# A change to a kernel

A Trainium2 kernel in raw Bass. Each change is traced through the code before it is run; then its result is given, and at the end why.

## The inputs

From the reference program:

~~~python
kernel_name = 'mk_seq_postln_d1_jaxref_r4_702da6'
_drawn_inputs = setup_inputs
def setup_inputs(seed: int=0):
    np.random.seed(seed)
    _w = jnp.asarray
    def _L0_attn_setup():
        import jax, jax.numpy as jnp
        import numpy as np
        B, T, D = (4, 512, 256)
        def ste_sign(x):
            return jax.lax.stop_gradient(jnp.sign(x) - x) + x
        key = jax.random.key(seed)
        kx, kq, kk, kv = jax.random.split(key, 4)
        return {'x': jax.random.normal(kx, (B, T, D), dtype=jnp.float32), 'bv_q': jax.random.normal(kq, (D,), dtype=jnp.float32) * 0.02, 'bv_k': jax.random.normal(kk, (D,), dtype=jnp.float32) * 0.02, 'bv_v': jax.random.normal(kv, (D,), dtype=jnp.float32) * 0.02}
    _L0_attn_in = _L0_attn_setup()
    def _L0_ffn_setup():
        import math
        import jax, jax.numpy as jnp
        import numpy as np
        CAPACITY_FACTOR = 1.25
        key = jax.random.key(seed)
        ks = jax.random.split(key, 5)
        B, S, H, F, E = (4, 1024, 256, 256, 32)
        scale_in = 1.0 / math.sqrt(H)
        scale_mid = 1.0 / math.sqrt(F)
        return {'x': jax.random.normal(ks[0], (B, S, H), dtype=jnp.float32), 'w_router': jax.random.normal(ks[1], (H, E), dtype=jnp.float32) * scale_in, 'w_gate': jax.random.normal(ks[2], (E, H, F), dtype=jnp.float32) * scale_in, 'w_up': jax.random.normal(ks[3], (E, H, F), dtype=jnp.float32) * scale_in, 'w_down': jax.random.normal(ks[4], (E, F, H), dtype=jnp.float32) * scale_mid}
    _L0_ffn_in = _L0_ffn_setup()
    _d = {'L0_attn_x': _L0_attn_in['x'], 'L0_attn_bv_q': _L0_attn_in['bv_q'], 'L0_attn_bv_k': _L0_attn_in['bv_k'], 'L0_attn_bv_v': _L0_attn_in['bv_v'], 'L0_ffn_w_router': _L0_ffn_in['w_router'], 'L0_ffn_w_gate': _L0_ffn_in['w_gate'], 'L0_ffn_w_up': _L0_ffn_in['w_up'], 'L0_ffn_w_down': _L0_ffn_in['w_down']}
    _x0 = _d['L0_attn_x']
    _d['L0_attn_x'] = jax.random.normal(jax.random.fold_in(jax.random.key(seed), 1), (4, 2048, 256), dtype=_x0.dtype)
    del _x0
    return _d
def setup_inputs(seed=0):
    import zlib
    import numpy as np
    out = dict(_drawn_inputs(seed))
    spreads = {}
    factors = {}
    for name, (base, spread) in spreads.items():
        noise = np.random.default_rng([zlib.crc32(name.encode()), seed]).standard_normal(out[name].shape)
        drawn = base * np.exp(spread * noise) if base else spread * noise
        out[name] = jnp.asarray(drawn.astype(out[name].dtype))
    for name, factor in factors.items():
        out[name] = (out[name] * factor).astype(out[name].dtype)
    return out
~~~

## The kernel

This version passes the check below. Parts that the changes do not touch are left out, as marked.

~~~python
from contextlib import ExitStack
import numpy as np
import concourse.bass as bass
from concourse import mybir
ALU = mybir.AluOpType
ACT = mybir.ActivationFunctionType
AX_X = mybir.AxisListType.X
F32 = mybir.dt.float32
F32R = mybir.dt.float32r
BF16 = mybir.dt.bfloat16
U32 = mybir.dt.uint32
P = 128
EPS = 1e-5
MASKED = -30000.0
SKIP = 65536.0
NOBODY = 1 << 20
GT = 4
GQ = GT * P
RING = 4
SUM = {0: (2, 3, 4, 4), 1: (10, 11, 12, 12), 2: (22, 23, 24, 24),
       3: (38, 39, 40, 40)}
STATS = {3: 1, 0: 6, 1: 15, 2: 26}
NORM = {3: (3, 4), 0: (13, 13), 1: (21, 21), 2: (29, 29)}
TURN = {3: 4, 0: 13, 1: 21, 2: 29}
COPY = {3: 6, 0: 15, 1: 23, 2: 31}
ROUTE = {3: 6, 0: 15, 1: 23, 2: 31}
PICK = {3: 8, 0: 17, 1: 25, 2: 33}
COUNT = {3: 9, 0: 18, 1: 26, 2: 34}
EXPS = {3: 9, 0: 18, 1: 26, 2: 34}
PLACE = {3: 11, 0: 20, 1: 28, 2: 36}
GATE = {3: (14, 16), 0: (19, 22), 1: (27, 30), 2: (35, 37)}
ALONE = {3: (7, 8, 10, 10), 0: (16, 17, 18, 19), 1: (24, 25, 26, 27), 2: (32, 34, 36, 38)}
AHEAD = (0, 1)
SIGN = {2: 5, 3: 13, 0: 28, 1: 33}
PREP = {2: 6, 3: 15, 0: 31, 1: 34}
QUERY = {2: 7, 3: 16, 0: 32, 1: 37}
KEY = {1: (4, 5), 2: (11, 12), 3: (19, 20), 0: (35, 37)}
VHIGH = {2: 10, 3: 24, 0: 33, 1: 36}
def kernel_body(nc, x, bv_q, bv_k, bv_v, w_router, w_gate, w_up, w_down, out):
    B, T, D = x.shape
    E, _, F = w_gate.shape
    NT = B * T // P
    NG = T // GQ
    DC, FC = D // P, F // P
    N_TOK = B * T
    CAP = -(-5 * N_TOK // (4 * E))
    ROW = D + 2
    CT = -(-CAP // P)
    CFULL = CAP // P
    CREST = CAP - CFULL * P
    SLOTS = E * CAP
    ZR = 2
    assert NG == 4 and DC == 2 and FC == 2 and NT == 64 and CREST > 0 and E == 32
    STEPS = [(g, j) for g in range(NG) for j in range(GT * g + GT)]
    OFF = [0, 4, 12, 24]
    NS = len(STEPS)
    END = [OFF[g] + GT * g + GT for g in range(NG)]
    U = 4
    assert (E - 4) % U == 0
    out_rows = out.rearrange("b t d -> (b t) d")
    buf = nc.dram_tensor("expert_rows", [SLOTS, ROW], F32)
    buf_rows = buf.ap()
    with ExitStack() as ctx:
        def sb(name, shape, dt):
            return ctx.enter_context(nc.sbuf_tensor(name, shape, dt))
        def sem(name):
            return ctx.enter_context(nc.semaphore(name))
        ps = ctx.enter_context(nc.psum_tensor("ps", [P, 8, 512], F32))
# ... lines 69 to 74 left out
        tok = sb("tok", [P, GT], U32)
        mhalf = sb("mhalf", [P, GT], F32)
        mone = sb("mone", [P, GT], F32)
        bvec = sb("bvec", [P, 2, DC], F32)
        bsgn = sb("bsgn", [P, 2, DC], F32)
        bv_row = sb("bv_row", [P, D], F32)
        qk_sgn = sb("qk_sgn", [P, DC], F32)
        w_r = sb("w_r", [P, DC, E], F32)
        spare = sb("spare", [P, 1], F32)
        xall = sb("xall", [P, NT, D], F32)
        v_hl = sb("v_hl", [P, 2, T // P, D], F32R)
        sgn = sb("sgn", [P, GT, D], BF16)
        q_t = sb("q_t", [P, DC, T], BF16)
        k_t = sb("k_t", [P, DC, T], BF16)
        a_ring = sb("a_ring", [P, RING, GQ], F32)
        hl_ring = sb("hl_ring", [P, 2, RING, GQ], F32R)
        res_even = sb("res", [P, GT, D], F32)
        stats = sb("stats", [P, 2, GT, 6], F32)
        mv = sb("mv", [P, GT, 2], F32)
        small = sb("small", [P, 8, GT], F32)
        xrow = sb("xrow", [P, 2, GT, ROW], F32)
        alone = sb("alone", [P, 2, GT, D], F32)
        x1_t = sb("x1_t", [P, DC, GQ], F32)
        lg = sb("lg", [P, GT, E], F32)
        top = sb("top", [P, GT, 8], F32)
        topi = sb("topi", [P, GT, 8], U32)
        topf = sb("topf", [P, GT], F32)
        hot = sb("hot", [P, GT, E], BF16)
        below = sb("below", [P, GT, E], F32)
        sg = sb("sg", [P, 2, GT, E], F32)
        quot = sb("quot", [P, GT, E], F32)
        pm = sb("pm", [P, GT, E], F32)
# ... lines 107 to 113 left out
        XN = DC * CAP
# ... lines 115 to 117 left out
        HN = FC * CAP
# ... lines 119 to 122 left out
        RO = CT * ROW
        res_odd = xs[:, :, :, :].rearrange("p s t w -> p (s t w)")[:, RO:RO + GT * D]\
            .rearrange("p (i d) -> p i d", d=D)
        res = (res_even, res_odd)
        z = sb("z", [P, 2, CT, D], F32)
        v_f32 = z[:, :, :, :].rearrange("p a t d -> p (a t) d")[:, 0:GT, :]
# ... lines 129 to 155 left out
        stats_step = sem("stats_step")
        mv_ready = sem("mv_ready")
        rstd_step = sem("rstd_step")
        x1_ready = sem("x1_ready")
        x1_turned = sem("x1_turned")
        x1t_ready = sem("x1t_ready")
# ... lines 162 to 173 left out
        tok_step = sem("tok_step")
        alone_ready = sem("alone_ready")
        alone_out = [sem(f"alone_out{i}") for i in range(2)]
        scattered = [sem(f"scattered{i}") for i in range(2)]
        raw_in = [sem(f"raw_in{i}") for i in range(U)]
        xs_in = [sem(f"xs_in{i}") for i in range(U)]
# ... lines 180 to 194 left out
        ids_half = sem("ids_half")
        ids_ready = sem("ids_ready")
        os_ready = sem("os_ready")
        os_out = [sem(f"os_out{i}") for i in range(2)]
        def atleast(eng, s, value, settle=False):
            if isinstance(value, int) and value <= 0:
                return
            if settle and not isinstance(value, int):
                value = eng.to_reg(value)
                eng.wait_ge(consts, 10)
            eng.wait_ge(s, value)
        block = ctx.enter_context(nc.Block())
        RN = 6
        M0, M1 = 6, 7
        def cols(k):
            g, j = STEPS[k]
            return g, j, max(0, j - GT * g) * P
        @block.sync
        def _(sp):
            def load_x(b, q):
                src = x[b, q * GQ:(q + 1) * GQ, :].rearrange("(i p) d -> p i d", p=P)
                sp.dma_start(xall[:, bass.ds(b * (T // P) + GT * q, GT), :], src).then_inc(x_in[q], 16)
            load_x(0, 0)
            for n, v in enumerate((bv_q, bv_k)):
                sp.dma_start(bvec[:, n, :], v.rearrange("(c p) -> p c", p=P),
# ... lines 220 to 228 left out
            def store_alone(G, par):
                atleast(sp, alone_ready, (G + 1) * GT)
                dst = out_rows[bass.ds(G * GQ, GQ), :].rearrange("(i p) d -> p i d", p=P)
                sp.dma_start(dst, alone[:, par, :, :]).then_inc(alone_out[par], 16)
# ... lines 233 to 238 left out
            def load_raw(e, s):
                for n, w in enumerate((w_gate, w_up, w_down)):
                    sp.dma_start(raw[:, s, 2 * n:2 * n + 2, :],
                                 w[e].rearrange("(c p) f -> p c f", p=P)).then_inc(raw_in[s], 16)
            def load_xs(e, s):
                rows = buf_rows[bass.ds(e * CAP, CAP), :]
                sp.dma_start(xs[:, s, 0:CFULL, :],
                             rows[0:CFULL * P, :].rearrange("(i p) w -> p i w", p=P)).then_inc(xs_in[s], 16)
                sp.dma_start(xs[0:CREST, s, CFULL, :], rows[CFULL * P:CAP, :]).then_inc(xs_in[s], 16)
# ... lines 248 to 253 left out
            for par in range(2):
                sp.wait_ge(scattered[par], 16 * GT * B * NG // 2)
            for e in range(U):
                load_xs(e, e)
# ... lines 258 to 270 left out
        def _(pool):
# ... lines 272 to 280 left out
            g_.memset(onesb[:, :], 1.0).then_inc(consts, 1)
            g_.memset(mhalf[:, :], -0.5).then_inc(consts, 1)
            g_.memset(mone[:, :], -1.0).then_inc(consts, 1)
            g_.memset(spare[:, :], 0.0).then_inc(consts, 1)
            pool.wait_ge(consts_step, 4)
            for m in (ident, identb):
                g_.affine_select(out=m[:, :], in_=m[:, :], compare_op=ALU.not_equal, fill=1.0, base=0,
                                 pattern=[[-1, P]], channel_multiplier=1).then_inc(consts, 1)
            g_.affine_select(out=tri[:, :], in_=tri[:, :], compare_op=ALU.is_ge, fill=0.0, base=0,
                             pattern=[[1, P]], channel_multiplier=-1).then_inc(consts, 1)
            g_.affine_select(out=maskb[:, :], in_=maskb[:, :], compare_op=ALU.is_ge, fill=MASKED, base=0,
                             pattern=[[1, P]], channel_multiplier=-1).then_inc(consts, 1)
            g_.iota(iota_e[:, :, :], pattern=[[0, GT], [1, E]], base=0, channel_multiplier=0,
                    allow_small_or_imprecise_dtypes=True).then_inc(consts, 1)
            g_.iota(tok[:, :], pattern=[[P, GT]], base=0, channel_multiplier=1,
                    allow_small_or_imprecise_dtypes=True).then_inc(consts, 1)
            def values_signed(b, q):
                atleast(pool, x_in[q], (b + 1) * 16, settle=True)
                atleast(pool, v_ready, b * NG + q, settle=True)
                g_.tensor_tensor(v_f32, xall[:, bass.ds(b * (T // P) + GT * q, GT), :],
                                 bv_row[:, :].unsqueeze(1).broadcast_to([P, GT, D]), ALU.mult).then_inc(vs_ready, 1)
            def values_low(b, q):
                sl = slice(GT * q, GT * q + GT)
                atleast(pool, vh_ready, b * NG + q + 1, settle=True)
                g_.tensor_tensor(v_hl[:, 1, sl, :], v_f32, v_hl[:, 0, sl, :].bitcast(F32), ALU.subtract)\
                    .then_inc(v_ready, 1)
            def rstd(G, par):
                atleast(pool, mv_ready, (G + 1) * GT, settle=True)
                atleast(pool, alone_ready, G * GT, settle=True)
                base = G * RN
                atleast(pool, x1_ready, G * GT, settle=True)
                var = mv[:, :, 1]
                g_.tensor_scalar(small[:, 0, :], var, EPS, None, ALU.add).then_inc(rstd_step, 1)
                atleast(pool, rstd_step, base + 1, settle=True)
                g_.tensor_tensor(small[:, 1, :], small[:, 0, :], mhalf[:, :], ALU.pow).then_inc(rstd_step, 1)
                atleast(pool, rstd_step, base + 2, settle=True)
                g_.tensor_tensor(small[:, 2, :], var, small[:, 1, :], ALU.mult).then_inc(rstd_step, 1)
                atleast(pool, rstd_step, base + 3, settle=True)
                g_.tensor_tensor(small[:, 3, :], small[:, 2, :], small[:, 1, :], ALU.mult).then_inc(rstd_step, 1)
                atleast(pool, rstd_step, base + 4, settle=True)
                g_.tensor_scalar(small[:, 4, :], small[:, 3, :], EPS / 4, None, ALU.add).then_inc(rstd_step, 1)
                atleast(pool, rstd_step, base + 5, settle=True)
                g_.tensor_tensor(small[:, 5, :], small[:, 4, :], mhalf[:, :], ALU.pow).then_inc(rstd_step, 1)
            def rows_numbered(G, half, par):
                atleast(pool, scattered[par], half * 16 * GT, settle=True)
                g_.tensor_copy(xrow[:, par, :, D + 1].bitcast(U32), tok[:, :]).then_inc(tok_step, 1)
                atleast(pool, tok_step, G * 2 + 1, settle=True)
                g_.tensor_scalar(tok[:, :], tok[:, :], float(GQ), None, ALU.add).then_inc(tok_step, 1)
                atleast(pool, tok_step, G * 2 + 2, settle=True)
            def scatter(G, par):
                atleast(pool, gate_ready, G + 1, settle=True)
                atleast(pool, slot_ready, G + 1, settle=True)
                for i in range(GT):
                    g_.indirect_dma_start(
                        out=buf_rows, out_offset=bass.IndirectOffsetOnAxis(ap=slot[:, par, i:i + 1], axis=0),
                        in_=xrow[:, par, i, :], in_offset=None, bounds_check=SLOTS - 1,
                        oob_is_err=False).then_inc(scattered[par], 16)
            def batch(b, first, last):
                n = b * NG
                if not first:
                    rstd(n - 1, 1)
                    rows_numbered(n - 1, 2 * b - 1, 1)
                rstd(n, 0)
                values_signed(b, 2)
                values_low(b, 2)
                rows_numbered(n, 2 * b, 0)
                if not first:
                    scatter(n - 1, 1)
                rstd(n + 1, 1)
                values_signed(b, 3)
                if first:
                    pool.wait_ge(zero_out, 16 * (SLOTS // (P * ZR)))
                rows_numbered(n + 1, 2 * b, 1)
                scatter(n, 0)
                rstd(n + 2, 0)
                values_low(b, 3)
                if not last:
                    values_signed(b + 1, 0)
                rows_numbered(n + 2, 2 * b + 1, 0)
                scatter(n + 1, 1)
                if not last:
                    values_low(b + 1, 0)
                    values_signed(b + 1, 1)
                scatter(n + 2, 0)
                if not last:
                    values_low(b + 1, 1)
# ... lines 367 to 377 left out
            def numbers(R, n):
                e, p = R * U + n, n % 2
                atleast(pool, xs_in[n % U], 32 * (R + n // U + 1), settle=True)
                if n // 2 > 1 or not isinstance(R, int) or R > 0:
                    atleast(pool, os_out[p], 16 * CT * (R * (U // 2) + n // 2 - 1), settle=True)
                for t, rows in ((slice(0, CFULL), P), (slice(CFULL, CT), CREST)):
                    g_.tensor_copy(ids[0:rows, n % U, t], xs[0:rows, n % U, t, D + 1].bitcast(U32))\
                        .then_inc(ids_half, 1)
                atleast(pool, ids_half, 2 * e + 2, settle=True)
                pool.sem_inc(ids_ready, 1)
            def second_rstd(R, n):
                e, p = R * U + n, n % 2
                atleast(pool, zmv_ready, (e + 1) * CT, settle=True)
                g_.tensor_scalar(zrs[:, p, 0, :], zmv[:, p, :, 1], EPS / 4, None, ALU.add).then_inc(zr_step, 1)
                g_.tensor_tensor(zrs[:, p, 3, :], zmv[:, p, :, 0], mone[:, 0:CT], ALU.mult).then_inc(zr_step, 1)
                atleast(pool, zr_step, 3 * e + 2, settle=True)
                g_.tensor_tensor(zrs[:, p, 1, :], zrs[:, p, 0, :], mhalf[:, 0:CT], ALU.pow)\
                    .then_inc(zr_step, 1)
                atleast(pool, zr_step, 3 * e + 3, settle=True)
                g_.tensor_tensor(zrs[:, p, 2, :], zrs[:, p, 3, :], zrs[:, p, 1, :], ALU.mult)\
                    .then_inc(zrs_ready, 1)
            def store(R, n, tiles=range(CT)):
                e, p = R * U + n, n % 2
                atleast(pool, ids_ready, e + 1, settle=True)
                for t in tiles:
                    atleast(pool, os_ready, e * CT + t + 1, settle=True)
                    rows = P if t < CFULL else CREST
                    g_.indirect_dma_start(
                        out=out_rows, out_offset=bass.IndirectOffsetOnAxis(ap=ids[0:rows, n % U, t:t + 1], axis=0),
                        in_=o_s[0:rows, p, t, :], in_offset=None, bounds_check=N_TOK - 1,
                        oob_is_err=False).then_inc(os_out[p], 16)
# ... lines 409 to 411 left out
            for par in range(2):
                pool.wait_ge(alone_out[par], 16 * B * NG // 2)
            def turn(R, n):
                if n >= 3:
                    store(R, n - 3, range(1))
                if n >= 2:
                    second_rstd(R, n - 2)
                numbers(R, n)
                if n >= 3:
                    store(R, n - 3, range(1, CT))
            turn(0, 0)
            turn(0, 1)
            turn(0, 2)
            with pool.Fori(0, (E - 4) // U) as R:
                for n in range(3, 3 + U):
                    turn(R, n)
            RL = (E - 4) // U
            turn(RL, 3)
            store(RL, 1, range(1))
            second_rstd(RL, 2)
# ... lines 432 to 439 left out
        def _(act):
            s_ = nc.scalar
            act.wait_ge(consts, 10)
            s_.activation(spare[:, :], spare[:, :], ACT.Sigmoid).then_inc(table_ready, 1)
            act.wait_ge(small_in, 64)
            s_.activation(bsgn[:, :, :], bvec[:, :, :], ACT.Sign).then_inc(bsgn_ready, 1)
            s_.activation(bv_row[:, :], bv_row[:, :], ACT.Sign).then_inc(bsgn_ready, 1)
            act.wait_ge(bsgn_ready, 2)
            def signs(b, q):
                act.wait_ge(x_in[q], (b + 1) * 16)
                atleast(act, sgn_turned, b * NG + q)
                s_.activation(sgn[:, :, :], xall[:, bass.ds(b * (T // P) + GT * q, GT), :], ACT.Sign)\
                    .then_inc(sgn_ready, 1)
            def values_high(b, q):
                act.wait_ge(vs_ready, b * NG + q + 1)
                atleast(act, pv_done, (b - 1) * NS + OFF[3] + GT * q + GT)
                s_.activation(v_hl[:, 0, GT * q:GT * q + GT, :], v_f32, ACT.Copy).then_inc(vh_ready, 1)
            def keys(b, q, c):
                n = b * NG + q
                act.wait_ge(qt_ready, n + 1)
                s_.activation(k_t[:, c, q * GQ:(q + 1) * GQ], q_t[:, c, q * GQ:(q + 1) * GQ], ACT.Copy,
                              scale=qk_sgn[:, c:c + 1]).then_inc(kt_ready, 1)
            def weights(b, k):
                g, j, lo = cols(k)
                n = b * NS + k
                act.wait_ge(scores_ready, n + 1)
                atleast(act, al_ready, n - RING + 1)
                atleast(act, pv_done, n - RING + 1)
                r = k % RING
                s_.activation(a_ring[:, r, lo:GQ], ps[:, k % 2, lo:GQ], ACT.Sigmoid, scale=0.25)\
                    .then_inc(a_ready, 1)
                s_.activation(hl_ring[:, 0, r, lo:GQ], ps[:, k % 2, lo:GQ], ACT.Sigmoid, scale=0.25)\
                    .then_inc(ah_ready, 1)
            def copy_x1t(G):
                act.wait_ge(x1_turned, G + 1)
                atleast(act, logits_done, G)
                for c in range(DC):
                    s_.activation(x1_t[:, c, :], ps[:, M0 + c, :], ACT.Copy).then_inc(x1t_ready, 1)
            def rows_alone(G, half, par, tiles=range(GT)):
                act.wait_ge(rstd_step, (G + 1) * RN)
                act.wait_ge(x1_ready, (G + 1) * GT)
                atleast(act, alone_out[par], half * 16)
                for i in tiles:
                    s_.activation(alone[:, par, i, :], xrow[:, par, i, 0:D], ACT.Copy,
                                  scale=small[:, 5, i:i + 1]).then_inc(alone_ready, 1)
            def gates(G):
                act.wait_ge(below_ready, G + 1)
                atleast(act, gate_ready, G)
                s_.activation(sg[:, 0, :, :], below[:, :, :], ACT.Sigmoid).then_inc(sg_ready, 1)
                s_.activation(sg[:, 1, :, :], below[:, :, :], ACT.Sigmoid, scale=-1.0).then_inc(sg_ready, 1)
            def high_weights(R, n):
                e, s, p = R * U + n, n % U, n % 2
                act.wait_ge(raw_in[s], 48 * (R + n // U + 1))
                atleast(act, gu_done, FC * (e - 1))
                atleast(act, wl_ready, e - 1)
                s_.activation(w_h[:, p, :, :], raw[:, s, 0:4, :], ACT.Copy).then_inc(wh_ready, 1)
            def batch(b, first, last):
                for k in range(NS):
                    weights(b, k)
                    for g in (3, 0, 1, 2):
                        if g == 3 and first:
                            continue
                        bb = b - 1 if g == 3 else b
                        if k == COPY[g]:
                            copy_x1t(bb * NG + g)
                        if k == EXPS[g]:
                            gates(bb * NG + g)
                        for i in range(GT):
                            if k == ALONE[g][i]:
                                rows_alone(bb * NG + g, 2 * b + {3: -1, 0: 0, 1: 0, 2: 1}[g], g % 2, range(i, i + 1))
                    if first and k == 3:
                        values_high(0, 1)
                    for q in range(NG):
                        for c in range(DC):
                            if k == KEY[q][c] and not (q == 0 and last):
                                keys(b + 1 if q == 0 else b, q, c)
                        if q in AHEAD and last:
                            continue
                        bb = b + 1 if q in AHEAD else b
                        if k == SIGN[q]:
                            signs(bb, q)
                        if k == VHIGH[q]:
                            values_high(bb, q)
                    if last and k in (NS - 4, NS - 2):
                        act.wait_ge(pv_done, (B - 1) * NS + OFF[3] + 2 * GT)
                        high_weights(0, (k - NS + 4) // 2)
            signs(0, 0)
            signs(0, 1)
            act.wait_ge(qksgn_ready, 1)
            for c in range(DC):
                keys(0, 0, c)
            values_high(0, 0)
            batch(0, True, False)
            with act.Fori(1, B - 1) as b:
                batch(b, False, False)
            batch(B - 1, False, True)
            copy_x1t(B * NG - 1)
            gates(B * NG - 1)
            rows_alone(B * NG - 1, 2 * B - 1, 1)
            act.wait_ge(table_ready, 1)
            s_.activation(spare[:, :], spare[:, :], ACT.Silu).then_inc(table_ready, 1)
            def high_x(R, n):
                e, p = R * U + n, n % 2
                act.wait_ge(xs_turned, e + 1)
                atleast(act, gu_done, FC * (e - 1))
                atleast(act, xl_ready, e - 1)
                s_.activation(x_h[:, p, :, :], ps[:, 0:DC, 0:CAP], ACT.Copy).then_inc(xh_ready, 1)
            def silu(R, n, f):
                e = R * U + n
                act.wait_ge(gu_done, FC * e + f + 1)
                atleast(act, h_ready, FC * (e - 1) + f + 1)
                s_.activation(act_s[:, f, :], ps[:, 2 + 2 * f, 0:CAP], ACT.Silu).then_inc(silu_ready, 1)
            def second_norm(R, n):
                e, p = R * U + n, n % 2
                act.wait_ge(zrs_ready, e + 1)
                atleast(act, os_out[p], 16 * CT * (R * (U // 2) + n // 2))
                for t in range(CT):
                    rows = P if t < CFULL else CREST
                    s_.activation(o_s[0:rows, p, t, :], z[0:rows, p, t, :], ACT.Identity,
                                  bias=zrs[0:rows, p, 2, t:t + 1], scale=zrs[0:rows, p, 1, t:t + 1])\
                        .then_inc(os_ready, 1)
            def turn(R, n, ahead=True):
                if ahead and n >= 1:
                    high_weights(R, n + 1)
                silu(R, n, 0)
                if ahead:
                    high_x(R, n + 1)
                if n >= 2:
                    second_norm(R, n - 2)
                silu(R, n, 1)
            for par in range(2):
                act.wait_ge(alone_out[par], 16 * B * NG // 2)
            high_x(0, 0)
            turn(0, 0)
            turn(0, 1)
            with act.Fori(0, (E - 4) // U) as R:
                for n in range(2, 2 + U):
                    turn(R, n)
            RL = (E - 4) // U
            turn(RL, 2)
            turn(RL, 3, ahead=False)
            second_norm(RL, 2)
            second_norm(RL, 3)
        @block.tensor
        def _(pe):
            mm = nc.tensor.matmul
            def keep_warm(n, bank=0, moving=q_t[:, 0, 0:GQ]):
                for _ in range(n):
                    mm(ps[:, bank, 0:moving.shape[-1]], onesb[:, :], moving, start=True, stop=True)
# ... lines 589 to 622 left out
            def turn_signs(b, q):
                n = b * NG + q
                pe.wait_ge(sgn_ready, n + 1)
                o = ps[:, M1, :].bitcast(BF16).rearrange("p (c t) -> p c t", c=DC)
                for c in range(DC):
                    for i in range(GT):
                        last = nc.tensor.transpose(o[:, c, i * P:(i + 1) * P], sgn[:, i, c * P:(c + 1) * P],
                                                   identb[:, :])
                last.then_inc(sgn_turned, 1)
            def turn_x1(G, par):
                for i in range(GT):
                    pe.wait_ge(x1_ready, G * GT + i + 1)
                    for c in range(DC):
                        last = nc.tensor.transpose(ps[:, M0 + c, i * P:(i + 1) * P],
                                                   xrow[:, par, i, c * P:(c + 1) * P], ident[:, :])
                last.then_inc(x1_turned, 1)
            def router(G):
                pe.wait_ge(x1t_ready, DC * (G + 1))
                for i in range(GT):
                    for c in range(DC):
                        last = mm(ps[:, M0, i * E:(i + 1) * E], x1_t[:, c, i * P:(i + 1) * P], w_r[:, c, :],
                                  start=(c == 0), stop=(c == DC - 1))
                last.then_inc(logits_done, 1)
            def counts(G):
                pe.wait_ge(hot_ready, G + 1)
                pe.wait_ge(seen_ready, G + 1)
                for i in range(GT):
                    o = ps[:, M0, i * E:(i + 1) * E]
                    mm(o, tri[:, :], hot[:, i, :], start=True, stop=False)
                    for h in range(i):
                        mm(o, onesb[:, :], hot[:, h, :], start=False, stop=False)
                    last = mm(o, onesb[:, :], seen[:, :], start=False, stop=True)
                last.then_inc(counts_done, 1)
            def batch(b, first, last):
                for k in range(NS):
                    if k + 2 < NS:
                        scores(b, k + 2)
                    elif not last:
                        scores(b + 1, k + 2 - NS)
                    values(b, k)
                    for g in (3, 0, 1, 2):
                        if g == 3 and first:
                            continue
                        G = (b - 1 if g == 3 else b) * NG + g
                        if k == TURN[g]:
                            prepared = b * NG + 2 + sum(PREP[q] < k for q in (2, 3, 0, 1))
                            if last:
                                prepared = min(prepared, B * NG)
                            atleast(pe, pos_read, G)
                            pe.wait_ge(qt_ready, prepared)
                            turn_x1(G, g % 2)
                        if k == ROUTE[g]:
                            router(G)
                        if k == COUNT[g]:
                            counts(G)
                    for q in range(NG):
                        if k == PREP[q] and not (q in AHEAD and last):
                            bb = b + 1 if q in AHEAD else b
                            atleast(pe, qt_ready, bb * NG + q)
                            turn_signs(bb, q)
# ... lines 683 to 696 left out
            G = B * NG - 1
# ... lines 698 to 705 left out
            def turn_x(R, n):
                e, s = R * U + n, n % U
                pe.wait_ge(xs_in[s], 32 * (R + n // U + 1))
                atleast(pe, xh_ready, e)
                atleast(pe, xl_ready, e)
                for c in range(DC):
                    for t in range(CT):
                        m = P if t < CFULL else CREST
                        last = nc.tensor.transpose(ps[:, c, t * P:t * P + m], xs[0:m, s, t, c * P:(c + 1) * P],
                                                   ident[0:m, 0:m])
                last.then_inc(xs_turned, 1)
# ... lines 717 to 732 left out
            def down(R, n):
                e, s, p = R * U + n, n % U, n % 2
                pe.wait_ge(h_ready, FC * (e + 1))
                pe.wait_ge(raw_in[s], 48 * (R + n // U + 1))
                atleast(pe, z_step, e * CT)
                for t in range(CT):
                    m = P if t < CFULL else CREST
                    o = ps[0:m, 6 + t // 2, (t % 2) * D:(t % 2 + 1) * D]
                    for f in range(FC):
                        last = mm(o, act_h[:, p, f, t * P:t * P + m], raw[:, s, 4 + f, :], start=(f == 0),
                                  stop=(f == FC - 1))
                    last.then_inc(y_done, 1)
            def turn(R, n, ahead=True):
                gate_up(R, n, 0)
                if ahead:
                    turn_x(R, n + 1)
                if n >= 1:
                    down(R, n - 1)
                gate_up(R, n, 1)
# ... lines 752 to 754 left out
            keep_warm(8, bank=M0)
            turn(0, 0)
            turn(0, 1)
            with pe.Fori(0, (E - 4) // U) as R:
                for n in range(2, 2 + U):
                    turn(R, n)
            RL = (E - 4) // U
            turn(RL, 2)
            turn(RL, 3, ahead=False)
            down(RL, 3)
        @block.vector
        def _(dve):
            v_ = nc.vector
            dve.wait_ge(bsgn_ready, 1)
            v_.tensor_tensor(qk_sgn[:, :], bsgn[:, 0, :], bsgn[:, 1, :], ALU.mult).then_inc(qksgn_ready, 1)
            v_.memset(seen[:, :], 0.0).then_inc(seen_ready, 1)
            dve.wait_ge(qksgn_ready, 1)
            dve.wait_ge(consts, 10)
            def queries(b, q):
                n = b * NG + q
                dve.wait_ge(sgn_turned, n + 1)
                o = ps[:, M1, :].bitcast(BF16).rearrange("p (c t) -> p c t", c=DC)
                v_.tensor_copy(q_t[:, :, q * GQ:(q + 1) * GQ], o).then_inc(qt_ready, 1)
            def low(b, k):
                g, j, lo = cols(k)
                n = b * NS + k
                r = k % RING
                dve.wait_ge(a_ready, n + 1)
                dve.wait_ge(ah_ready, n + 1)
                atleast(dve, pv_done, n - RING + 1)
                v_.tensor_tensor(hl_ring[:, 1, r, lo:GQ], a_ring[:, r, lo:GQ],
                                 hl_ring[:, 0, r, lo:GQ].bitcast(F32), ALU.subtract).then_inc(al_ready, 1)
            def residual(G, i, done, par):
                dve.wait_ge(pv_done, done)
                v_.tensor_tensor(res[par][:, i, :], ps[:, 2 + i, 0:D], xall[:, G * GT + i, :], ALU.add)\
                    .then_inc(res_ready, 1)
            def row_statistics(G, i, par):
                dve.wait_ge(res_ready, G * GT + i + 1)
                v_.bn_stats(stats[:, par, i, :], res[par][:, i, :]).then_inc(stats_step, 1)
            def statistics(G, par):
                row_statistics(G, GT - 1, par)
                dve.wait_ge(stats_step, (G + 1) * GT)
                atleast(dve, rstd_step, G * 6, settle=True)
                for i in range(GT):
                    v_.bn_aggr(mv[:, i, :], stats[:, par, i, :]).then_inc(mv_ready, 1)
            def normalise(G, turn, par, tiles=range(GT)):
                dve.wait_ge(rstd_step, G * 6 + 2)
                dve.wait_ge(mv_ready, (G + 1) * GT)
                atleast(dve, scattered[par], turn * 16 * GT)
                for i in tiles:
                    v_.tensor_scalar(xrow[:, par, i, 0:D], res[par][:, i, :], mv[:, i, 0:1], small[:, 1, i:i + 1],
                                     ALU.subtract, ALU.mult).then_inc(x1_ready, 1)
            SN = 13
            def pick(G, part):
                base = G * SN
                if part == 0:
                    dve.wait_ge(logits_done, G + 1)
                    v_.tensor_copy(lg[:, :, :], ps[:, M0, 0:GT * E].rearrange("p (i e) -> p i e", e=E))\
                        .then_inc(lg_ready, 1)
                    atleast(dve, lg_ready, G + 1, settle=True)
                    for i in range(GT):
                        v_.max(top[:, i, :], lg[:, i, :]).then_inc(route_step, 1)
                    dve.wait_ge(route_step, base + 4)
                    atleast(dve, sg_ready, 2 * G)
                    v_.tensor_tensor(below[:, :, :], lg[:, :, :], top[:, :, 0:1].broadcast_to([P, GT, E]),
                                     ALU.subtract).then_inc(below_ready, 1)
                    return
                atleast(dve, route_step, base + 4, settle=True)
                for i in range(GT):
                    v_.max_index(topi[:, i, :], top[:, i, :], lg[:, i, :]).then_inc(route_step, 1)
                dve.wait_ge(route_step, base + 8)
                v_.tensor_copy(topf[:, :], topi[:, :, 0]).then_inc(route_step, 1)
                dve.wait_ge(route_step, base + 9)
                v_.tensor_tensor(hot[:, :, :], iota_e[:, :, :],
                                 topf[:, :].unsqueeze(2).broadcast_to([P, GT, E]), ALU.is_equal)\
                    .then_inc(hot_ready, 1)
            def place(G, par):
                base = G * SN + 9
                dve.wait_ge(counts_done, G + 1)
                v_.tensor_tensor(pm[:, :, :], hot[:, :, :],
                                 ps[:, M0, 0:GT * E].rearrange("p (i e) -> p i e", e=E), ALU.mult)\
                    .then_inc(pos_read, 1)
                v_.tensor_reduce(hots[:, :], hot[:, :, :].rearrange("p i e -> p e i"), AX_X, ALU.add)\
                    .then_inc(route_step, 1)
                dve.wait_ge(pos_read, G + 1)
                v_.tensor_reduce(rt[:, 0, :], pm[:, :, :], AX_X, ALU.add).then_inc(route_step, 1)
                dve.wait_ge(route_step, base + 1)
                v_.tensor_tensor(seen[:, :], seen[:, :], hots[:, :], ALU.add).then_inc(seen_ready, 1)
                dve.wait_ge(route_step, base + 2)
                v_.tensor_scalar(rt[:, 1, :], rt[:, 0, :], CAP + 0.5, SKIP, ALU.is_gt, ALU.mult)\
                    .then_inc(route_step, 1)
                v_.scalar_tensor_tensor(out=rt[:, 2, :], in0=topf[:, :], scalar=float(CAP), in1=rt[:, 0, :],
                                        op0=ALU.mult, op1=ALU.add).then_inc(route_step, 1)
                dve.wait_ge(route_step, base + 4)
                v_.scalar_tensor_tensor(out=slot[:, par, :], in0=rt[:, 2, :], scalar=-1.0, in1=rt[:, 1, :],
                                        op0=ALU.add, op1=ALU.add).then_inc(slot_ready, 1)
            def gate(G, par, part):
                if part == 0:
                    dve.wait_ge(sg_ready, 2 * G + 2)
                    v_.reciprocal(quot[:, :, :], sg[:, 1, :, :]).then_inc(gate_step, 1)
                    dve.wait_ge(gate_step, 4 * G + 1)
                    v_.tensor_tensor(quot[:, :, :], quot[:, :, :], sg[:, 0, :, :], ALU.mult)\
                        .then_inc(gate_step, 1)
                    return
                dve.wait_ge(gate_step, 4 * G + 2)
                v_.tensor_reduce(rt[:, 3, :], quot[:, :, :], AX_X, ALU.add).then_inc(gate_step, 1)
                dve.wait_ge(gate_step, 4 * G + 3)
                v_.reciprocal(rt[:, 4, :], rt[:, 3, :]).then_inc(gate_step, 1)
                dve.wait_ge(gate_step, 4 * G + 4)
                v_.tensor_scalar(xrow[:, par, :, D], rt[:, 4, :], 0.5, None, ALU.mult).then_inc(gate_ready, 1)
            def low_weights(R, n):
                e, s, p = R * U + n, n % U, n % 2
                dve.wait_ge(wh_ready, e + 1)
                v_.tensor_tensor(w_l[:, p, :, :], raw[:, s, 0:4, :], w_h[:, p, :, :].bitcast(F32),
                                 ALU.subtract).then_inc(wl_ready, 1)
            def add_tile(b, g, i):
                residual(b * NG + g, i, b * NS + END[g] - GT + i + 1, g % 2)
                if i > 0:
                    row_statistics(b * NG + g, i - 1, g % 2)
            def batch(b, first, last):
                for k in range(NS):
                    low(b, k)
                    for g in range(NG):
                        for i in range(GT):
                            if k == SUM[g][i]:
                                add_tile(b, g, i)
                            if k + NS == SUM[g][i] and not first:
                                add_tile(b - 1, g, i)
                    for g in (3, 0, 1, 2):
                        if g == 3 and first:
                            continue
                        G = (b - 1 if g == 3 else b) * NG + g
                        turn = 2 * b + {3: -1, 0: 0, 1: 0, 2: 1}[g]
                        if k == STATS[g]:
                            statistics(G, g % 2)
                        for half in range(2):
                            if k == NORM[g][half]:
                                normalise(G, turn, g % 2, range(half * GT // 2, (half + 1) * GT // 2))
                        if k in (PICK[g], PICK[g] + 1):
                            pick(G, k - PICK[g])
                        if k == PLACE[g]:
                            place(G, g % 2)
                        for part in range(2):
                            if k == GATE[g][part]:
                                gate(G, g % 2, part)
                    for q in range(NG):
                        if k == QUERY[q] and not (q in AHEAD and last):
                            queries(b + 1 if q in AHEAD else b, q)
            queries(0, 0)
            queries(0, 1)
            dve.wait_ge(vh_ready, 1)
            v_.tensor_tensor(v_hl[:, 1, 0:GT, :], v_f32, v_hl[:, 0, 0:GT, :].bitcast(F32), ALU.subtract)\
                .then_inc(v_ready, 1)
            batch(0, True, False)
            with dve.Fori(1, B - 1) as b:
                batch(b, False, False)
            batch(B - 1, False, True)
            G = B * NG - 1
            add_tile(B - 1, 3, 2)
            add_tile(B - 1, 3, 3)
            statistics(G, 1)
            low_weights(0, 0)
            normalise(G, 2 * B - 1, 1)
            low_weights(0, 1)
            pick(G, 0)
            pick(G, 1)
            gate(G, 1, 0)
            gate(G, 1, 1)
            place(G, 1)
            v_.memset(zmv[:, :, :, :], 0.0).then_inc(zmv_clear, 1)
            dve.wait_ge(zmv_clear, 1)
            def low_x(R, n):
                e, p = R * U + n, n % 2
                dve.wait_ge(xh_ready, e + 1)
                atleast(dve, gu_done, FC * (e - 1))
                v_.tensor_tensor(x_l[:, p, :, :], ps[:, 0:DC, 0:CAP], x_h[:, p, :, :].bitcast(F32),
                                 ALU.subtract).then_inc(xl_ready, 1)
            def hidden(R, n, f):
                e, p = R * U + n, n % 2
                dve.wait_ge(silu_ready, FC * e + f + 1)
                atleast(dve, y_done, (e - 1) * CT)
                v_.tensor_tensor(act_h[:, p, f, :], act_s[:, f, :], ps[:, 3 + 2 * f, 0:CAP], ALU.mult)\
                    .then_inc(h_ready, 1)
            def z_statistics(e, t, rows, p):
                dve.wait_ge(z_step, e * CT + t + 1)
                v_.bn_stats(zst[0:rows, t, :], z[0:rows, p, t, :]).then_inc(zst_step, 1)
            def combine(R, n):
# ... lines 942 to 944 left out
                for t in range(CT):
                    rows = P if t < CFULL else CREST
                    dve.wait_ge(y_done, e * CT + min(CT, t // 2 * 2 + 2))
                    v_.scalar_tensor_tensor(out=z[0:rows, p, t, :],
                                            in0=ps[0:rows, 6 + t // 2, (t % 2) * D:(t % 2 + 1) * D],
                                            scalar=xs[0:rows, s, t, D:D + 1], in1=xs[0:rows, s, t, 0:D],
                                            op0=ALU.mult, op1=ALU.add).then_inc(z_step, 1)
                    if t > 0:
                        z_statistics(e, t - 1, P, p)
                z_statistics(e, CT - 1, CREST, p)
                atleast(dve, zrs_ready, e - 1, settle=True)
                for t in range(CT):
                    rows = P if t < CFULL else CREST
                    atleast(dve, zst_step, e * CT + t + 1, settle=True)
                    v_.bn_aggr(zmv[0:rows, p, t, :], zst[0:rows, t, :]).then_inc(zmv_ready, 1)
            def turn(R, n, ahead=True):
                hidden(R, n, 0)
                if ahead:
                    low_x(R, n + 1)
                if ahead and n >= 1:
                    low_weights(R, n + 1)
                if n >= 1:
                    combine(R, n - 1)
                hidden(R, n, 1)
            low_x(0, 0)
            turn(0, 0)
            turn(0, 1)
            with dve.Fori(0, (E - 4) // U) as R:
                for n in range(2, 2 + U):
                    turn(R, n)
            RL = (E - 4) // U
            turn(RL, 2)
            turn(RL, 3, ahead=False)
            combine(RL, 3)
_INS = ["L0_attn_x", "L0_attn_bv_q", "L0_attn_bv_k", "L0_attn_bv_v", "L0_ffn_w_router", "L0_ffn_w_gate",
        "L0_ffn_w_up", "L0_ffn_w_down"]
_OUTS = [((4, 2048, 256), "float32")]
def kernel(**inputs):
# ... lines 983 to 988 left out
    for name in _INS:
        a = _np.ascontiguousarray(inputs[name])
        arrays[f"in_{name}_dram"] = a
        args.append(nc.dram_tensor(f"in_{name}_dram", a.shape, _mybir.dt.from_np(a.dtype), kind="ExternalInput").ap())
    for i, (shape, dtype) in enumerate(_OUTS):
        dt = _mybir.dt.from_np(_np.dtype(dtype))
        args.append(nc.dram_tensor(f"out_{i}_dram", shape, dt, kind="ExternalOutput").ap())
# ... lines 996 to 1000 left out
~~~

## The check

Each version is built for the chip and then run in the instruction-level simulator with its race detector on. The run must end, and the outputs must be finite and agree with the reference within bounds. A version can fail by a data race, a semaphore race, a deadlock, NaN or inf, wrong values, a read of memory that it has not written, or a refusal by the build. The simulator fills memory that was never written with NaN and refuses most reads of bytes that still belong to an earlier tile.

## Change 1, to the kernel above

~~~diff
--- before.py
+++ after.py
@@ -20,7 +20,7 @@
 SUM = {0: (2, 3, 4, 4), 1: (10, 11, 12, 12), 2: (22, 23, 24, 24),
        3: (38, 39, 40, 40)}
 STATS = {3: 1, 0: 6, 1: 15, 2: 26}
-NORM = {3: (3, 4), 0: (13, 13), 1: (21, 21), 2: (29, 29)}
+NORM = {3: (3, 3, 4, 4), 0: (10, 11, 12, 13), 1: (18, 19, 20, 21), 2: (28, 28, 29, 29)}
 TURN = {3: 4, 0: 13, 1: 21, 2: 29}
 COPY = {3: 6, 0: 15, 1: 23, 2: 31}
 ROUTE = {3: 6, 0: 15, 1: 23, 2: 31}
@@ -91,7 +91,7 @@
         res_even = sb("res", [P, GT, D], F32)
         stats = sb("stats", [P, 2, GT, 6], F32)
         mv = sb("mv", [P, GT, 2], F32)
-        small = sb("small", [P, 8, GT], F32)
+        small = sb("small", [P, 2, 8, GT], F32)
         xrow = sb("xrow", [P, 2, GT, ROW], F32)
         alone = sb("alone", [P, 2, GT, D], F32)
         x1_t = sb("x1_t", [P, DC, GQ], F32)
@@ -204,7 +204,7 @@
                 eng.wait_ge(consts, 10)
             eng.wait_ge(s, value)
         block = ctx.enter_context(nc.Block())
-        RN = 6
+        RN = 8
         M0, M1 = 6, 7
         def cols(k):
             g, j = STEPS[k]
@@ -306,21 +306,23 @@
                     .then_inc(v_ready, 1)
             def rstd(G, par):
                 atleast(pool, mv_ready, (G + 1) * GT, settle=True)
-                atleast(pool, alone_ready, G * GT, settle=True)
+                atleast(pool, alone_ready, (G - 1) * GT, settle=True)
                 base = G * RN
                 atleast(pool, x1_ready, G * GT, settle=True)
                 var = mv[:, :, 1]
-                g_.tensor_scalar(small[:, 0, :], var, EPS, None, ALU.add).then_inc(rstd_step, 1)
-                atleast(pool, rstd_step, base + 1, settle=True)
-                g_.tensor_tensor(small[:, 1, :], small[:, 0, :], mhalf[:, :], ALU.pow).then_inc(rstd_step, 1)
+                g_.tensor_scalar(small[:, par, 0, :], var, EPS, None, ALU.add).then_inc(rstd_step, 1)
+                g_.tensor_tensor(small[:, par, 6, :], mv[:, :, 0], mone[:, :], ALU.mult).then_inc(rstd_step, 1)
                 atleast(pool, rstd_step, base + 2, settle=True)
-                g_.tensor_tensor(small[:, 2, :], var, small[:, 1, :], ALU.mult).then_inc(rstd_step, 1)
+                g_.tensor_tensor(small[:, par, 1, :], small[:, par, 0, :], mhalf[:, :], ALU.pow).then_inc(rstd_step, 1)
                 atleast(pool, rstd_step, base + 3, settle=True)
-                g_.tensor_tensor(small[:, 3, :], small[:, 2, :], small[:, 1, :], ALU.mult).then_inc(rstd_step, 1)
-                atleast(pool, rstd_step, base + 4, settle=True)
-                g_.tensor_scalar(small[:, 4, :], small[:, 3, :], EPS / 4, None, ALU.add).then_inc(rstd_step, 1)
+                g_.tensor_tensor(small[:, par, 7, :], small[:, par, 6, :], small[:, par, 1, :], ALU.mult).then_inc(rstd_step, 1)
+                g_.tensor_tensor(small[:, par, 2, :], var, small[:, par, 1, :], ALU.mult).then_inc(rstd_step, 1)
                 atleast(pool, rstd_step, base + 5, settle=True)
-                g_.tensor_tensor(small[:, 5, :], small[:, 4, :], mhalf[:, :], ALU.pow).then_inc(rstd_step, 1)
+                g_.tensor_tensor(small[:, par, 3, :], small[:, par, 2, :], small[:, par, 1, :], ALU.mult).then_inc(rstd_step, 1)
+                atleast(pool, rstd_step, base + 6, settle=True)
+                g_.tensor_scalar(small[:, par, 4, :], small[:, par, 3, :], EPS / 4, None, ALU.add).then_inc(rstd_step, 1)
+                atleast(pool, rstd_step, base + 7, settle=True)
+                g_.tensor_tensor(small[:, par, 5, :], small[:, par, 4, :], mhalf[:, :], ALU.pow).then_inc(rstd_step, 1)
             def rows_numbered(G, half, par):
                 atleast(pool, scattered[par], half * 16 * GT, settle=True)
                 g_.tensor_copy(xrow[:, par, :, D + 1].bitcast(U32), tok[:, :]).then_inc(tok_step, 1)
@@ -475,13 +477,19 @@
                 atleast(act, logits_done, G)
                 for c in range(DC):
                     s_.activation(x1_t[:, c, :], ps[:, M0 + c, :], ACT.Copy).then_inc(x1t_ready, 1)
+            def normalise(G, turn, par, tiles=range(GT)):
+                act.wait_ge(rstd_step, G * RN + 4)
+                atleast(act, scattered[par], turn * 16 * GT)
+                for i in tiles:
+                    s_.activation(xrow[:, par, i, 0:D], res[par][:, i, :], ACT.Identity,
+                                  bias=small[:, par, 7, i:i + 1], scale=small[:, par, 1, i:i + 1]).then_inc(x1_ready, 1)
             def rows_alone(G, half, par, tiles=range(GT)):
                 act.wait_ge(rstd_step, (G + 1) * RN)
                 act.wait_ge(x1_ready, (G + 1) * GT)
                 atleast(act, alone_out[par], half * 16)
                 for i in tiles:
                     s_.activation(alone[:, par, i, :], xrow[:, par, i, 0:D], ACT.Copy,
-                                  scale=small[:, 5, i:i + 1]).then_inc(alone_ready, 1)
+                                  scale=small[:, par, 5, i:i + 1]).then_inc(alone_ready, 1)
             def gates(G):
                 act.wait_ge(below_ready, G + 1)
                 atleast(act, gate_ready, G)
@@ -500,13 +508,17 @@
                         if g == 3 and first:
                             continue
                         bb = b - 1 if g == 3 else b
+                        turn = 2 * b + {3: -1, 0: 0, 1: 0, 2: 1}[g]
+                        for i in range(GT):
+                            if k == NORM[g][i]:
+                                normalise(bb * NG + g, turn, g % 2, range(i, i + 1))
                         if k == COPY[g]:
                             copy_x1t(bb * NG + g)
                         if k == EXPS[g]:
                             gates(bb * NG + g)
                         for i in range(GT):
                             if k == ALONE[g][i]:
-                                rows_alone(bb * NG + g, 2 * b + {3: -1, 0: 0, 1: 0, 2: 1}[g], g % 2, range(i, i + 1))
+                                rows_alone(bb * NG + g, turn, g % 2, range(i, i + 1))
                     if first and k == 3:
                         values_high(0, 1)
                     for q in range(NG):
@@ -533,6 +545,7 @@
             with act.Fori(1, B - 1) as b:
                 batch(b, False, False)
             batch(B - 1, False, True)
+            normalise(B * NG - 1, 2 * B - 1, 1)
             copy_x1t(B * NG - 1)
             gates(B * NG - 1)
             rows_alone(B * NG - 1, 2 * B - 1, 1)
@@ -786,6 +799,7 @@
                                  hl_ring[:, 0, r, lo:GQ].bitcast(F32), ALU.subtract).then_inc(al_ready, 1)
             def residual(G, i, done, par):
                 dve.wait_ge(pv_done, done)
+                atleast(dve, x1_ready, (G - 1) * GT)
                 v_.tensor_tensor(res[par][:, i, :], ps[:, 2 + i, 0:D], xall[:, G * GT + i, :], ALU.add)\
                     .then_inc(res_ready, 1)
             def row_statistics(G, i, par):
@@ -794,16 +808,9 @@
             def statistics(G, par):
                 row_statistics(G, GT - 1, par)
                 dve.wait_ge(stats_step, (G + 1) * GT)
-                atleast(dve, rstd_step, G * 6, settle=True)
+                atleast(dve, rstd_step, G * RN, settle=True)
                 for i in range(GT):
                     v_.bn_aggr(mv[:, i, :], stats[:, par, i, :]).then_inc(mv_ready, 1)
-            def normalise(G, turn, par, tiles=range(GT)):
-                dve.wait_ge(rstd_step, G * 6 + 2)
-                dve.wait_ge(mv_ready, (G + 1) * GT)
-                atleast(dve, scattered[par], turn * 16 * GT)
-                for i in tiles:
-                    v_.tensor_scalar(xrow[:, par, i, 0:D], res[par][:, i, :], mv[:, i, 0:1], small[:, 1, i:i + 1],
-                                     ALU.subtract, ALU.mult).then_inc(x1_ready, 1)
             SN = 13
             def pick(G, part):
                 base = G * SN
@@ -884,12 +891,8 @@
                         if g == 3 and first:
                             continue
                         G = (b - 1 if g == 3 else b) * NG + g
-                        turn = 2 * b + {3: -1, 0: 0, 1: 0, 2: 1}[g]
                         if k == STATS[g]:
                             statistics(G, g % 2)
-                        for half in range(2):
-                            if k == NORM[g][half]:
-                                normalise(G, turn, g % 2, range(half * GT // 2, (half + 1) * GT // 2))
                         if k in (PICK[g], PICK[g] + 1):
                             pick(G, k - PICK[g])
                         if k == PLACE[g]:
@@ -914,7 +917,6 @@
             add_tile(B - 1, 3, 3)
             statistics(G, 1)
             low_weights(0, 0)
-            normalise(G, 2 * B - 1, 1)
             low_weights(0, 1)
             pick(G, 0)
             pick(G, 1)
~~~

### Trace

1. Hunks in order.
 - `NORM`: four trip numbers per group instead of two.
 - `small`: `[P, 2, 8, GT]`, a half per parity (128 bytes more per partition).
 - `RN`: 6 to 8.
 - `rstd`: eight Pool instructions, new rows 6 and 7; its `alone_ready` wait falls from `G * GT` to `(G - 1) * GT`.
 - New ACT `normalise`: reads `res[par]` and `small` rows 7 and 1, writes `xrow[par]`, increments `x1_ready`.
 - `rows_alone`: reads `small[:, par, 5]`.
 - ACT batch and tail: calls added.
 - `residual`: new wait on `x1_ready`.
 - `statistics`: `G * RN`.
 - DVE `normalise` and its calls: removed.

2. Does the count in `rstd` match its waits? The increments run: row 0 gives base+1, row 6 base+2, row 1 base+3, row 7 base+4, row 2 base+5, row 3 base+6, row 4 base+7, row 5 base+8. Row 1 needs row 0, and the wait is base+2. Rows 7 and 2 need row 1, and the wait is base+3. Row 3 needs row 2 (base+5), row 4 needs row 3 (base+6), row 5 needs row 4 (base+7). The total is 8 = `RN`, so G=0 ends at 8, G=1 at 16, G=15 at 128. `rows_alone` waits `(G + 1) * RN` and gets row 5.

3. Can ACT's `act.wait_ge(rstd_step, G * RN + 4)` be met by row 2's increment while row 7 is unfinished? No Pool wait stands between those two. The Trainium skill's GPSIMD page says an instruction completes when all eight cores are done, and that a core starts N+1 after finishing its share of N. Row 2 done on all cores therefore implies row 7 done on all cores, so the fourth increment is row 7's. Row 1 was already waited for at base+3. Both operands are ready.

4. Is `mone` written before row 6 reads it? It is a Pool memset counted in `consts`. `rstd` first waits `mv_ready`, which DVE increments only after `dve.wait_ge(consts, 10)`. That closes it, and the shape `[P, GT]` equals that of `mv[:, :, 0]`.

5. Reuse of `small[par]` under the weaker wait. Its previous contents belong to G-2. `alone_ready >= (G - 1) * GT` covers groups up to G-2: for G=2 the value is 4, the rows of group 0. `x1_ready >= G * GT` covers `normalise` of groups up to G-1. Pool's own chain for G-1 ended, because `mv_ready` for G follows DVE's `rstd_step >= G * RN`. For G=0 the value is -4 and `atleast` returns; for G=1 it is 0. All readers are covered.

6. `mv` is single. DVE rewrites it in `statistics` after `rstd_step >= G * RN`, when both Pool uses for G-1 (row 0's and row 2's variance, row 6's mean) are complete. The old DVE reader is gone, so no other reader remains in the printed code.

7. `res[par]` is now read on another engine. `residual` for G overwrites data of G-2, with the new wait `x1_ready >= (G - 1) * GT`, which includes all four tiles of G-2. At G=2 it is 4. On the read side, `normalise` depends on `rstd`, which depends on `mv_ready`; bn_aggr follows `stats_step`, and each bn_stats follows `res_ready`. Both directions are ordered.

8. What went with the DVE block? Its `scattered[par]` wait also protected `gate`'s column D and `slot[par]` from the scatter of G-2. The new path is: ACT waits `scattered[par] >= turn * 64`, then `x1_ready`, PE turn, `copy_x1t`, router, `logits_done`, which DVE waits for in `pick` before `place` and `gate(1)`. Even `gate(0)` follows `sg_ready`, hence `below_ready`. The `mv_ready` wait protected `stats[par]`: the wait in `residual` reaches it through `x1_ready`, `rstd_step` and `mv_ready`. Nothing is left bare.

9. `xrow[par]` written by ACT. Old readers are PE's transposes (`copy_x1t` waited `x1_turned` for G-2), the scatter DMA (`scattered`) and ACT's `rows_alone` for G-2 (`alone_ready` passes through `rstd`). The turn counts match: for g=0, 2b earlier even scatters; for g=1, 2b; for g=2, 2b+1; for g=3 of batch b-1, 2b-1; at the tail, 2B-1.

10. Deadlock, middle batch, n=4b. NORM 3 at k=3 needs DVE's `STATS` at k=1, which needs `low` for k=1; ACT has issued weights through k=3. Pool's preceding work needs the previous batch's `VHIGH` (33, 36) and gate 37, all earlier.
 NORM 0 at k=10 needs STATS at 6; Pool has only group n-1 before it.
 NORM 1 at k=18: Pool first does `values_low(b, 2)` (VHIGH 10), then `scatter(n - 1, 1)` (DVE gate 16), then `rstd(n + 1)` (STATS 15, `alone_ready` of g=3, issued by k=10). `gates(n)`, also at k=18, needs pick at DVE k=17, which follows COPY at ACT k=15. All are reachable with weights issued through 18.
 NORM 2 at k=28: Pool needs `scatter(n, 0)` (DVE 22) and STATS 26, and `alone_ready` of g=0 from k≤19. Reachable.

11. Does DVE's new wait in `residual` close a cycle? SUM 0 at k=2 needs g=2 of the previous batch (ACT 28, 29). SUM 1 at k=10 needs g=3 (ACT 3, 4). SUM 2 at 22 needs g=0 (10 to 13). SUM 3 at 38 needs g=1 (18 to 21). Each lies well behind. PE's TURN trips 4, 13, 21 and 29 equal the last NORM trip, and turn_x1 follows values of that trip; ACT's normalise there waits for DVE and Pool work of earlier trips only.

12. First and last batch. In the first, g=3 is skipped on both engines; Pool's `zero_out` wait precedes `rstd(n + 2)` and depends on DMAs, with the issuing lines left out and unchanged. At the tail ACT calls `normalise` before `copy_x1t`; DVE's `low_weights` needs `wh_ready` from the last batch's trips 36 and 38, issued earlier. Pool's tail is among the left-out lines and not judged.

13. Legality and values. ACT Identity takes scale and bias as `[P, 1]` SBUF operands, as `second_norm` also does. The ScalarE page says ACTIVATE computes func(scale * in + bias) with one rounding, and lists identity-like fillers in every table set. rstd*x - mean*rstd equals (x - mean)*rstd up to rounding. Could rounding flip a routing choice? Only a near tie of two logits at about 1e-6; rare among 8192 tokens, not excluded.

14. Weighing: no fault was found in the printed lines. The riskiest access is ACT's read of `res[par]` against DVE's rewrite, closed by `atleast(dve, x1_ready, (G - 1) * GT)`; next is the mid-chain wait of base+4, closed by in-order core work. The forecast is a pass, with the residual risk in the rounding of step 13 and the left-out tail.

Verdict before the run: it passes the check (chance of passing: 87 in 100).

### Result

The version passed the check. It also gave the right result on a Trainium2 chip.

## Why change 1 passed

A near version deadlocked:

~~~text
DeadlockException: Deadlock detected!
simulate(): machine quiescent with 12 timeline(s) still parked — deadlock:
  Core 0: ACT waits for PL, PL waits for ACT.
  The program has branches, so an instruction said to be still to come may never run.
  Core 0: ACT is stuck at I-1621 (Activation, kernel.py:484): rstd_step (Sem127) is 8 and must be >= 12. PL I-445 (TensorScalarPtr, kernel.py:313) would add 1, but comes 1 instruction after I-444, where PL is stuck; 87 more instructions would add to it.
[cut]
~~~

From that version to this one:

~~~diff
--- before.py
+++ after.py
@@ -92,5 +92,5 @@
         stats = sb("stats", [P, 2, GT, 6], F32)
         mv = sb("mv", [P, GT, 2], F32)
-        small = sb("small", [P, 8, GT], F32)
+        small = sb("small", [P, 2, 8, GT], F32)
         xrow = sb("xrow", [P, 2, GT, ROW], F32)
         alone = sb("alone", [P, 2, GT, D], F32)
@@ -307,21 +307,21 @@
             def rstd(G, par):
                 atleast(pool, mv_ready, (G + 1) * GT, settle=True)
-                atleast(pool, alone_ready, G * GT, settle=True)
+                atleast(pool, alone_ready, (G - 1) * GT, settle=True)
                 base = G * RN
                 atleast(pool, x1_ready, G * GT, settle=True)
                 var = mv[:, :, 1]
-                g_.tensor_scalar(small[:, 0, :], var, EPS, None, ALU.add).then_inc(rstd_step, 1)
-                g_.tensor_tensor(small[:, 6, :], mv[:, :, 0], mone[:, :], ALU.mult).then_inc(rstd_step, 1)
+                g_.tensor_scalar(small[:, par, 0, :], var, EPS, None, ALU.add).then_inc(rstd_step, 1)
+                g_.tensor_tensor(small[:, par, 6, :], mv[:, :, 0], mone[:, :], ALU.mult).then_inc(rstd_step, 1)
                 atleast(pool, rstd_step, base + 2, settle=True)
-                g_.tensor_tensor(small[:, 1, :], small[:, 0, :], mhalf[:, :], ALU.pow).then_inc(rstd_step, 1)
+                g_.tensor_tensor(small[:, par, 1, :], small[:, par, 0, :], mhalf[:, :], ALU.pow).then_inc(rstd_step, 1)
                 atleast(pool, rstd_step, base + 3, settle=True)
-                g_.tensor_tensor(small[:, 7, :], small[:, 6, :], small[:, 1, :], ALU.mult).then_inc(rstd_step, 1)
-                g_.tensor_tensor(small[:, 2, :], var, small[:, 1, :], ALU.mult).then_inc(rstd_step, 1)
+                g_.tensor_tensor(small[:, par, 7, :], small[:, par, 6, :], small[:, par, 1, :], ALU.mult).then_inc(rstd_step, 1)
+                g_.tensor_tensor(small[:, par, 2, :], var, small[:, par, 1, :], ALU.mult).then_inc(rstd_step, 1)
                 atleast(pool, rstd_step, base + 5, settle=True)
-                g_.tensor_tensor(small[:, 3, :], small[:, 2, :], small[:, 1, :], ALU.mult).then_inc(rstd_step, 1)
+                g_.tensor_tensor(small[:, par, 3, :], small[:, par, 2, :], small[:, par, 1, :], ALU.mult).then_inc(rstd_step, 1)
                 atleast(pool, rstd_step, base + 6, settle=True)
-                g_.tensor_scalar(small[:, 4, :], small[:, 3, :], EPS / 4, None, ALU.add).then_inc(rstd_step, 1)
+                g_.tensor_scalar(small[:, par, 4, :], small[:, par, 3, :], EPS / 4, None, ALU.add).then_inc(rstd_step, 1)
                 atleast(pool, rstd_step, base + 7, settle=True)
-                g_.tensor_tensor(small[:, 5, :], small[:, 4, :], mhalf[:, :], ALU.pow).then_inc(rstd_step, 1)
+                g_.tensor_tensor(small[:, par, 5, :], small[:, par, 4, :], mhalf[:, :], ALU.pow).then_inc(rstd_step, 1)
             def rows_numbered(G, half, par):
                 atleast(pool, scattered[par], half * 16 * GT, settle=True)
@@ -483,5 +483,5 @@
                 for i in tiles:
                     s_.activation(xrow[:, par, i, 0:D], res[par][:, i, :], ACT.Identity,
-                                  bias=small[:, 7, i:i + 1], scale=small[:, 1, i:i + 1]).then_inc(x1_ready, 1)
+                                  bias=small[:, par, 7, i:i + 1], scale=small[:, par, 1, i:i + 1]).then_inc(x1_ready, 1)
             def rows_alone(G, half, par, tiles=range(GT)):
                 act.wait_ge(rstd_step, (G + 1) * RN)
@@ -490,5 +490,5 @@
                 for i in tiles:
                     s_.activation(alone[:, par, i, :], xrow[:, par, i, 0:D], ACT.Copy,
-                                  scale=small[:, 5, i:i + 1]).then_inc(alone_ready, 1)
+                                  scale=small[:, par, 5, i:i + 1]).then_inc(alone_ready, 1)
             def gates(G):
                 act.wait_ge(below_ready, G + 1)
~~~

ACT now normalises group G at trips set by `NORM`, and the point most easily broken is Pool's wait on `alone_ready` at the head of `rstd`.

The near version had a single `small`, so `rstd(G)` asked `atleast(pool, alone_ready, G * GT, settle=True)`, that is, all of group G-1's alone rows. For G=1 this is 4. ACT issues group 0's rows at `ALONE[0]` = 16, 17, 18, 19. At trip 18 the loop handles g=0 before g=1, so three are issued. Then group 1's first `normalise` waits `rstd_step` for 1 * 8 + 4 = 12. The fourth row stands at trip 19, behind that wait.

The message agrees: 8 is group 0's full count, 12 is wanted, and Pool stands just before the `TensorScalarPtr` that opens `rstd`. It does not print Pool's semaphore, but it says that Pool waits for ACT. Of the three semaphores awaited at the head of `rstd`, ACT raises `alone_ready` and `x1_ready`; group 0's `x1_ready` reached 4 at trip 13, which leaves `alone_ready`, the only one of these waits that the repair changes.

Here `small[:, par, ...]` separates neighbouring groups, so `(G - 1) * GT` is enough. For G=1 it is 0 and `atleast` returns. For G=2 it is 4, reached at trip 19, before 28. In a later batch g=1 needs g=3's rows, issued by trip 10, before 18.

The rule comes from the code: a wait must not need an instruction queued later on the engine that it holds up.

The trace in hindsight. Steps 5 and 10 decided it: step 5 shows that two halves of `small` need only group G-2's alone rows, and step 10 places those rows before the next `normalise` ("`alone_ready` of g=3, issued by k=10"; g=0 by k≤19). Step 14 named the read of `res[par]` as the riskiest access, while the near version broke at the `alone_ready` wait, which step 14 does not mention. The pass shows that no flipped routing choice, step 13's doubt, took the outputs out of bounds for the inputs checked, and it settles the left-out Pool tail of step 12 for this run. The figure of 1e-6 in step 13 was a guess.

To carry over. When work moves to an engine that also performs the reads releasing its producer's buffer, list that engine's trips in program order, including group order within a trip. Check that each release the producer waits for is queued before the wait on the producer; here that took two halves of `small` and a wait one group older.
